# A change to a kernel

A Trainium2 kernel in raw Bass. Each change is traced through the code before it is run; then its result is given, and at the end why.

## The inputs

The reference program's inputs, by name, type and shape:

~~~text
x: float32 [2, 512, 128]
cond_1024: float32 [2, 128]
L0_cond_weight: float32 [128, 128]
L0_attn_w_qkv: float32 [384, 128]
L0_attn_w_out: float32 [128, 128]
L0_cond2_W_router: float32 [8, 256]
L0_cond2_router_bias: float32 [8]
L0_cond2_s_w1: float32 [2, 256, 128]
L0_cond2_s_w3: float32 [2, 256, 128]
L0_cond2_s_w2: float32 [2, 128, 256]
L0_cond2_r_w1: float32 [8, 128, 128]
L0_cond2_r_w2: float32 [8, 128, 128]
L0_ffn_W1: float32 [128, 32]
L0_ffn_b1: float32 [32]
L0_ffn_W2: float32 [32, 8]
L0_ffn_b2: float32 [8]
L0_ffn_Wa: float32 [8, 128, 512]
L0_ffn_Wb: float32 [8, 512, 128]
~~~

## The kernel

This version passes the check below. Parts that the changes do not touch are left out, as marked.

~~~python
import numpy as np
from contextlib import ExitStack
import concourse.bass as bass
from concourse import mybir
ALU = mybir.AluOpType
ACT = mybir.ActivationFunctionType
AX = mybir.AxisListType
F32 = mybir.dt.float32
F32R = mybir.dt.float32r
BF16 = mybir.dt.bfloat16
U32 = mybir.dt.uint32
P = 128
B, S, D = 2, 512, 128
NT = B * S
H, HD = 16, 8
HG = 4
NG = H // HG
GROUPS = B * NG
KB = S // P
VC = 2 * HD
MXU = 12
STU = 6
BIG = -1.0e30
BANK = 512
EXPERTS, SHARED, HID_S, HID_R = 8, 2, 256, 128
ZONES, TOPZ, DFF, RH = 8, 3, 512, 32
MX_UNITS = [(0, (0, 1)), (0, (2, 3)), (1, (0, 1)), (1, (2, 3))] + \
           [(qb, (j,)) for qb in (2, 3) for j in range(HG)]
SH_UNITS = SHARED * HID_S // P
EXP_UNITS = SH_UNITS + EXPERTS
ZM = DFF // P
FFN_UNITS = TOPZ * ZM
E_TOTAL = B * EXP_UNITS
STEPS = B * TOPZ
UNITS = [u for b in range(B) for u in
         [("shared", b, i) for i in range(SH_UNITS)] + [("routed", b, e) for e in range(EXPERTS)]] + \
        [("zone", b, i) for b in range(B) for i in range(FFN_UNITS)]
N_UNITS = len(UNITS)
AHEAD = MXU + 9
ST_ORDER = [("project", 1, 0), ("project", 1, 1), ("exp", 0, 0), ("exp", 0, 1)]
for _n in range(GROUPS):
    ST_ORDER += [("exp", _n, 2), ("exp", _n, 3)] + ([("stack", 2 * _n + 2, 0)] if _n in (1, 2) else [])
    ST_ORDER += [("exp", _n, 4), ("exp", _n, 5)] + ([("stack", 2 * _n + 3, 0)] if _n in (1, 2) else [])
    ST_ORDER += [("exp", _n + 1, 0), ("exp", _n + 1, 1)] if _n + 1 < GROUPS else []
RING = 3
LO_POOL = range(EXP_UNITS + SH_UNITS)
LAG = 3
ZSLOTS = 4
UP_COLS = SHARED * 2 * HID_S + EXPERTS * HID_R
DN_COLS = (SH_UNITS + EXPERTS) * D
C_SEL, C_ID, C_MASK, C_ONE, C_END = 0, 512, 640, 768, 769
W_OUT, W_R, W_RT, W_RB, W_IOTA, W_Z1, W_Z2, W_B1, W_B2 = 0, 128, 136, 168, 176, 184, 216, 224, 225
W_END = W_B2 + ZONES
def f32_of(ap):
    return ap.bitcast(F32)
def spread(units, others):
    total = sum(c for c, _ in others)
    order, done, k = [], 0.0, 0
    for cost, what in others:
        while k < len(units) and done >= k * total / len(units):
            order.append(units[k])
            k += 1
        order.append(what)
        done += cost
    return order + units[k:]
def program(nc, io, scratch, out):
    ctx = ExitStack()
    with ctx:
        def sb(name, shape, dt=F32):
            return ctx.enter_context(nc.sbuf_tensor("t_" + name, shape, dt))
        def sem(name):
            return ctx.enter_context(nc.semaphore(name))
        psum = ctx.enter_context(nc.psum_tensor("psum", [P, 8, BANK], F32))
        MX, ST, PV, QM = psum[:, 0:2, :], psum[:, 2:6, :], psum[:, 6, :], psum[:, 7, :]
        OUT, MISC = psum[:, 7, :], psum[:, 6, :]
# ... lines 76 to 92 left out
        q_pad = [sb(f"q_pad{s}", [P, HG, S], F32R) for s in range(2)]
# ... lines 94 to 114 left out
        rope_c, rope_s = [raw[:, at + B * S:at + B * S + S], o_sb[1][:]], [packed_sum[:], packed_out[:]]
        roped = x1[:].rearrange("p (i t) -> p i t", i=2)
        qk_hi = dn_hi[:, 0:2 * S].rearrange("p (i t) -> p i t", i=2)
        qk_lo = dn_lo[:, 0:2 * S].rearrange("p (i t) -> p i t", i=2)
# ... lines 119 to 149 left out
        zexp = sb("zexp", [1, B, TOPZ])
        zsum = sb("zsum", [1, B])
        zinv = sb("zinv", [1, B])
        zw = sb("zw", [1, B, TOPZ])
        ones_row = sb("ones_row", [1, P])
        zw_all = sb("zw_all", [P, B, TOPZ])
        names = """
            ld_cond ld_x1 ld_proj ld_rot ld_const ld_raw ld_small ld_zones
            pads_early ys_ready sq_ready dsum_ready dvar_ready dinv_ready xs_ready cond_ready xc_ready
            qk_ready v_ready v_copied rope_ready roped_ready hi_ready lo_ready sel_zero pad0_zero pads_zero v_ones
            const_ready rep_ready rep_copied mx_full mx_reduced mhi_ready m_ready qm_full qm_copied st_full
            exp_done masked pv_full pv_copied packed
            temb_ready w_hi w_lo inv_ready onorm_ready proj_ready x1_ready x1_hi_ready x1_lo_ready
            ld_sele sele_zero sele_ready gates_zero logits expneg gate_step gate_ready gateT_full gateT_copied
            up_full act_done silu_done h_ready hi_done lo_done down_done x2_ready x2_hi_ready x2_lo_ready
            x12_ready z_hid z_tanh z_logit z_step z_diff z_exp z_w z_bc z_all a_hi b_hi a_lo b_lo y_ready stored_y
            euler_ready""".split()
        sems = {n: sem(n) for n in names}
        (ld_cond, ld_x1, ld_proj, ld_rot, ld_const, ld_raw, ld_small, ld_zones,
         pads_early, ys_ready, sq_ready, dsum_ready, dvar_ready, dinv_ready, xs_ready, cond_ready, xc_ready,
         qk_ready, v_ready, v_copied, rope_ready, roped_ready, hi_ready, lo_ready, sel_zero, pad0_zero, pads_zero,
         v_ones, const_ready, rep_ready, rep_copied, mx_full, mx_reduced, mhi_ready, m_ready, qm_full, qm_copied,
         st_full, exp_done, masked, pv_full, pv_copied, packed,
         temb_ready, w_hi, w_lo, inv_ready, onorm_ready, proj_ready, x1_ready, x1_hi_ready, x1_lo_ready,
         ld_sele, sele_zero, sele_ready, gates_zero, logits, expneg, gate_step, gate_ready, gateT_full, gateT_copied,
         up_full, act_done, silu_done, h_ready, hi_done, lo_done, down_done, x2_ready, x2_hi_ready, x2_lo_ready,
         x12_ready, z_hid, z_tanh, z_logit, z_step, z_diff, z_exp, z_w, z_bc, z_all, a_hi, b_hi, a_lo, b_lo, y_ready,
         stored_y, euler_ready) = (sems[n] for n in names)
        q_padded = [sem(f"q_padded{s}") for s in range(2)]
        k_padded = [sem(f"k_padded{s}") for s in range(2)]
        stored = [sem(f"stored{s}") for s in range(2)]
        block = ctx.enter_context(nc.Block())
        def cols(b):
            return slice(b * S, (b + 1) * S)
        def up_cols(kind, i):
            if kind == "shared":
                e, m = divmod(i, HID_S // P)
                return [(2 * e + t) * HID_S + m * P for t in range(2)]
            return [SHARED * 2 * HID_S + i * P]
        def dn_col(kind, i):
            return i * D if kind == "shared" else (SH_UNITS + i) * D
        chunks = [(up_hi, up_lo, c, c) for c in range(0, UP_COLS, S)] + \
                 [(dn_hi, dn_lo, c, UP_COLS + c) for c in range(0, DN_COLS, S)]
        def pair_of(i):
            r = i % RING
            return psum[:, 2 * r:2 * r + 2, :]
        def slot_of(*item):
            return 2 * (ST_ORDER.index(item) % 2)
        def run(extras, i):
            for what in extras.get(i, []):
                what()
        @block.sync
        def _(sp):
# ... lines 203 to 211 left out
            sp.dma_start(gate_rows[:], io["sel_e"]).then_inc(ld_sele, 16)
            def pad_q(n):
                s = n % 2
                sp.wait_ge(rep_copied, 2 * n + 1)
                if n >= 2:
                    sp.wait_ge(mx_full, (n - 1) * MXU)
                for j in range(HG):
                    q = slice(32 * j, 32 * j + 32)
                    sp.dma_start(f32_of(q_pad[s][q, j, :]), f32_of(stacked[q, 2 * n, :])).then_inc(q_padded[s], 16)
            def pad_k(n):
                s = n % 2
                sp.wait_ge(rep_copied, 2 * n + 2)
                if n >= 2:
                    sp.wait_ge(st_full, (n - 1) * STU)
                for j in range(HG):
                    q = slice(32 * j, 32 * j + 32)
                    sp.dma_start(f32_of(k_pad[s][q, j, :]), f32_of(stacked[q, 2 * n + 1, :])).then_inc(k_padded[s], 16)
            def store_sums(n):
                sp.wait_ge(pv_copied, n + 1)
                sp.dma_start(scratch[n], o_sb[n % 2][:]).then_inc(stored[n % 2], 16)
            sp.wait_ge(pad0_zero, 1)
            pad_q(0)
            sp.wait_ge(pads_zero, 1)
            pad_k(0)
            pad_q(1)
            pad_k(1)
            pad_q(2)
            for n in range(GROUPS):
                if n + 3 < GROUPS:
                    pad_q(n + 3)
                if n + 2 < GROUPS:
                    pad_k(n + 2)
                store_sums(n)
                if n == 0:
                    sp.wait_ge(v_ready, B)
                    sp.wait_ge(roped_ready, 2 * B)
                    sp.dma_start(raw[:], io["experts"]).then_inc(ld_raw, 16)
                if n % NG == NG - 1:
# ... lines 250 to 269 left out
        def _(pool):
            G = nc.gpsimd
# ... lines 272 to 274 left out
            last.then_inc(pads_early, 1)
            G.memset(f32_of(sel[:]), 0.0).then_inc(sel_zero, 1)
            G.memset(dexp[:], -0.5).then_inc(sq_ready, 1)
            pool.wait_ge(ld_cond, 48)
            G.tensor_tensor(w_cond_sq, w_cond, w_cond, ALU.mult).then_inc(sq_ready, 1)
            pool.wait_ge(sq_ready, 2)
            pool.wait_ge(dvar_ready, 1)
            G.tensor_tensor(dinv[:], dvar[:], dexp[:], ALU.pow).then_inc(dinv_ready, 1)
            G.memset(f32_of(k_pad[0][:]), 0.0)
            G.memset(v_all[:], 1.0).then_inc(v_ones, 1)
            G.memset(f32_of(q_pad[1][:]), 0.0)
            G.memset(f32_of(k_pad[1][:]), 0.0).then_inc(pads_zero, 1)
            G.memset(ones_row[:], 1.0)
            G.memset(euler[:], float(np.e)).then_inc(euler_ready, 1)
            def split_low(k):
                hi, lo, c, at_ = chunks[k]
                pool.wait_ge(w_hi, k + 1)
                if k == UP_COLS // S:
                    pool.wait_ge(rep_ready, 2 * GROUPS)
                G.tensor_tensor(lo[:, c:c + S], raw[:, at_:at_ + S], f32_of(hi[:, c:c + S]),
                                ALU.subtract).then_inc(w_lo, 1)
            for i in range(2):
                pool.wait_ge(rope_ready, 4 + 2 * i + 2)
                pool.wait_ge(lo_ready, 2)
                G.tensor_tensor(roped[:, i, :], rope_c[i], rope_s[i], ALU.add).then_inc(roped_ready, 1)
            for n in range(GROUPS):
                for c in range(3):
                    pool.wait_ge(exp_done, STU * n + 2 * c + 2)
                    for o in ((0,) if c < 2 else (0, 3 * P)):
                        tri = probs[n % 2][:, c, :, o:o + P]
                        last = G.affine_select(out=tri, in_=tri, compare_op=ALU.is_ge, fill=0.0, base=0,
                                               pattern=[[0, HG], [1, P]], channel_multiplier=-1)
                    last.then_inc(masked, 1)
                    if n == 0 and c < 2:
                        pool.wait_ge(hi_ready, 2 + c + 1)
                        pool.wait_ge(rep_ready, 2 * NG)
                        G.tensor_tensor(qk_lo[:, c, :], roped[:, c, :], f32_of(qk_hi[:, c, :]),
                                        ALU.subtract).then_inc(lo_ready, 1)
                    for k in SPLITS.get((n, c), []):
                        split_low(k)
                if n == 4:
                    pool.wait_ge(rep_ready, 2 * GROUPS)
                    G.memset(f32_of(sel_e), 0.0).then_inc(sele_zero, 1)
                if n == GROUPS - 2:
                    for b in range(B):
                        pool.wait_ge(mx_full, GROUPS * MXU)
                        G.memset(f32_of(gates_t[b]), 0.0).then_inc(gates_zero, 1)
            for i in LO_POOL:
                pool.wait_ge(hi_done, i + 1)
                if i >= RING:
                    pool.wait_ge(down_done, i - RING + 1)
                G.tensor_tensor(h_lo[i % RING], hidden[i % RING], f32_of(h_hi[i % RING]),
                                ALU.subtract).then_inc(lo_done, 1)
            for b in range(B):
                pool.wait_ge(x1_ready, b + 1)
                pool.wait_ge(x2_ready, b + 1)
                G.tensor_tensor(x12[:, b, :], x1[:, cols(b)], x2[:, b, :], ALU.add).then_inc(x12_ready, 1)
                pool.wait_ge(z_diff, b + 1)
                G.tensor_tensor(zexp[:, b, :], euler[0:1, 0, 0:TOPZ], zdiff[:, b, :], ALU.pow).then_inc(z_exp, 1)
                for k in range(TOPZ):
                    z = b * TOPZ + k
                    w = zone_w[z % ZSLOTS]
                    zone = G.value_load(zidx[0:1, b, k:k + 1], min_val=0, max_val=ZONES - 1)
                    pool.wait_ge(a_hi, z + 1)
                    G.tensor_tensor(w[:, 1, :], zone_a[:, bass.ds(zone, 1), :], f32_of(w[:, 0, :]),
                                    ALU.subtract).then_inc(a_lo, 1)
                    pool.wait_ge(z_all, b + 1)
                    G.tensor_tensor(w[:, 2, :], zone_b[:, bass.ds(zone, 1), :],
                                    zw_all[:, b, k:k + 1].broadcast_to([P, DFF]), ALU.mult).then_inc(b_hi, 1)
        @block.vector
        def _(dve):
            V = nc.vector
            V.memset(f32_of(q_pad[0][:]), 0.0).then_inc(pad0_zero, 1)
            dve.wait_ge(ld_cond, 48)
            V.tensor_scalar(ys[:], cond[:], float(np.float32(1.0) / np.sqrt(np.float32(D))), None,
# ... lines 350 to 353 left out
            dve.wait_ge(dsum_ready, 1)
            V.tensor_scalar(dvar[:], QM[:, 0:B], 1e-8, None, ALU.add).then_inc(dvar_ready, 1)
            dve.wait_ge(dinv_ready, 1)
            def modulate(b):
                dve.wait_ge(cond_ready, b + 1)
                V.tensor_scalar(xc[:, b, :], PV, dinv[:, b:b + 1], None, ALU.mult).then_inc(xc_ready, 1)
            def rotate(b, i):
                dve.wait_ge(qk_ready, 2 * b + i + 1)
                if b:
                    dve.wait_ge(roped_ready, i + 1)
                V.tensor_tensor(rope_c[i], ST[:, 2 * i, :], cos_t, ALU.mult).then_inc(rope_ready, 1)
                V.tensor_tensor(rope_s[i], ST[:, 2 * i + 1, :], sin_t, ALU.mult).then_inc(rope_ready, 1)
            def reduce_max(n, u):
                s = n % 2
                qb, heads = MX_UNITS[u]
                width = P * (qb + 1)
                dve.wait_ge(mx_full, MXU * n + u + 1)
                for i, j in enumerate(heads):
                    scores = MX[:, u % 2, i * 2 * P:i * 2 * P + width]
                    last = V.tensor_tensor_reduce(scores, scores,
                                                  causal[:, S - width:S], 1.0, 3 * BIG, ALU.add, ALU.max,
                                                  row_max[s][:, qb, j:j + 1])
                last.then_inc(mx_reduced, 1)
            def place_max(n):
                s = n % 2
                dve.wait_ge(mx_reduced, MXU * (n + 1))
                if n >= 2:
                    dve.wait_ge(qm_full, n - 1)
                else:
                    dve.wait_ge(pads_early, 1)
                V.tensor_scalar(max_pad[s][:, :, :, 0], row_max[s][:], -1.0, None, ALU.mult).then_inc(mhi_ready, 1)
                dve.wait_ge(mhi_ready, n + 1)
                V.scalar_tensor_tensor(max_pad[s][:, :, :, 1], row_max[s][:], -1.0, max_pad[s][:, :, :, 0],
                                       ALU.mult, ALU.subtract).then_inc(m_ready, 1)
            def normalise(b, part, parts):
                c = slice(part * S // parts, (part + 1) * S // parts)
                dve.wait_ge(packed, 32 * (b + 1))
                done = b * P + (part + 1) * P // parts
                V.reciprocal(packed_sum[:, c], packed_sum[:, c]).then_inc(inv_ready, P // parts)
                if part == parts - 1:
                    dve.wait_ge(inv_ready, done)
                    V.tensor_tensor(packed_out[:], packed_out[:], packed_sum[:], ALU.mult).then_inc(onorm_ready, 1)
            def residual(b):
                dve.wait_ge(proj_ready, b + 1)
                bank = psum[:, 0, :] if b == 0 else MISC
                V.tensor_tensor(x1[:, cols(b)], bank, xT[:, cols(b)], ALU.add).then_inc(x1_ready, 1)
            def x1_low(b):
                dve.wait_ge(x1_hi_ready, b + 1)
                V.tensor_tensor(x1_lo[:, b, :], x1[:, cols(b)], f32_of(x1_hi[:, b, :]),
                                ALU.subtract).then_inc(x1_lo_ready, 1)
            steps = [0]
            def step(ins):
                steps[0] += 1
                ins.then_inc(gate_step, 1)
                dve.wait_ge(gate_step, steps[0])
# ... lines 409 to 448 left out
            def zstep(ins):
                zsteps[0] += 1
                ins.then_inc(z_step, 1)
                dve.wait_ge(z_step, zsteps[0])
            def choose_zones(b):
                dve.wait_ge(z_logit, b + 1)
                zstep(V.tensor_tensor(zl[:, b, :], MISC[0:1, 72:80], small[0:1, W_B2:W_B2 + ZONES], ALU.add))
                zstep(V.max(ztop[:, b, :], zl[:, b, :]))
                V.max_index(zidx[:, b, :], ztop[:, b, :], zl[:, b, :])
                V.tensor_scalar(zdiff[:, b, :], ztop[:, b, 0:TOPZ], ztop[:, b, 0:1], None,
                                ALU.subtract).then_inc(z_diff, 1)
            def weigh_zones(b):
                dve.wait_ge(z_exp, b + 1)
                zstep(V.tensor_reduce(zsum[:, b:b + 1], zexp[:, b, :], AX.X, ALU.add))
                zstep(V.reciprocal(zinv[:, b:b + 1], zsum[:, b:b + 1]))
                V.tensor_scalar(zw[:, b, :], zexp[:, b, :], zinv[:, b:b + 1], None, ALU.mult).then_inc(z_w, 1)
            def spread_weights(b):
                dve.wait_ge(z_bc, b + 1)
                V.tensor_copy(zw_all[:, b, :], MISC[:, 80:80 + TOPZ]).then_inc(z_all, 1)
            def zone_b_low(z):
                b, k = divmod(z, TOPZ)
                w = zone_w[z % ZSLOTS]
                dve.wait_ge(z_diff, b + 1)
                zone = V.value_load(zidx[0:1, b, k:k + 1], min_val=0, max_val=ZONES - 1)
                dve.wait_ge(b_hi, z + 1)
                V.scalar_tensor_tensor(w[:, 3, :], zone_b[:, bass.ds(zone, 1), :], zw_all[:, b, k:k + 1],
                                       f32_of(w[:, 2, :]), ALU.mult, ALU.subtract).then_inc(b_lo, 1)
# ... lines 476 to 496 left out
            def hidden_lo(i):
                r = i % RING
                src_ = act_out[r] if UNITS[i][0] == "zone" else hidden[r]
                if i in LO_POOL:
                    return
                dve.wait_ge(hi_done, i + 1)
                if i == LO_POOL.stop:
                    dve.wait_ge(lo_done, i)
                if i >= RING:
                    dve.wait_ge(down_done, i - RING + 1)
                V.tensor_tensor(h_lo[r], src_, f32_of(h_hi[r]), ALU.subtract).then_inc(lo_done, 1)
            def x2_low(b):
                dve.wait_ge(x2_hi_ready, b + 1)
                V.tensor_tensor(x2_lo[:, b, :], x2[:, b, :], f32_of(x2_hi[:, b, :]),
                                ALU.subtract).then_inc(x2_lo_ready, 1)
            def add_residual(b):
                dve.wait_ge(down_done, E_TOTAL + (b + 1) * FFN_UNITS)
                dve.wait_ge(x12_ready, b + 1)
                V.tensor_tensor(y[:, b, :], OUT, x12[:, b, :], ALU.add).then_inc(y_ready, 1)
            modulate(0)
            dve.wait_ge(ld_rot, 16)
            rotate(0, 0)
            dve.wait_ge(rope_ready, 2)
            V.tensor_tensor(roped[:, 0, :], rope_c[0], rope_s[0], ALU.add).then_inc(roped_ready, 1)
            rotate(0, 1)
            dve.wait_ge(hi_ready, 1)
            V.tensor_tensor(qk_lo[:, 0, :], roped[:, 0, :], f32_of(qk_hi[:, 0, :]), ALU.subtract).then_inc(lo_ready, 1)
            dve.wait_ge(rope_ready, 4)
            V.tensor_tensor(roped[:, 1, :], rope_c[1], rope_s[1], ALU.add).then_inc(roped_ready, 1)
            dve.wait_ge(ld_x1, 16)
            V.tensor_scalar(xs[:, 1, :], xT[:, cols(1)], ys[:, 1:2], None, ALU.mult).then_inc(xs_ready, 1)
            dve.wait_ge(hi_ready, 2)
            V.tensor_tensor(qk_lo[:, 1, :], roped[:, 1, :], f32_of(qk_hi[:, 1, :]), ALU.subtract).then_inc(lo_ready, 1)
            modulate(1)
            for k in range(GROUPS * MXU):
                reduce_max(k // MXU, k % MXU)
                if k in (10, 14):
                    rotate(1, (k - 10) // 4)
                if k % MXU == MXU - 1:
                    place_max(k // MXU)
                if k in NORM_AT:
                    normalise(0, NORM_AT.index(k), len(NORM_AT))
            dve.wait_ge(ld_small, 16)
            dve.wait_ge(mx_reduced, GROUPS * MXU)
            for b in range(B):
                V.tensor_copy(temb[:, b, :], cond[:, b:b + 1].broadcast_to([P, P])).then_inc(temb_ready, 1)
            residual(0)
# ... lines 544 to 567 left out
        def _(act):
            A = nc.scalar
            act.wait_ge(ld_const, 16)
            act.wait_ge(sel_zero, 1)
            A.copy(one_col[:], consts[:, C_ONE:C_ONE + 1])
            for g in range(NG):
                q = slice(32 * g, 32 * g + 32)
                A.copy(sel[q, g, :, :], consts[q, C_SEL:C_ID].rearrange("p (t m) -> p t m", t=4))
            A.copy(ident_b[:], consts[:, C_ID:C_MASK])
            A.copy(causal[:, S - P:S], consts[:, C_MASK:C_ONE]).then_inc(const_ready, 1)
            def take_hi(b, i):
                act.wait_ge(roped_ready, 2 * b + i + 1)
                if b:
                    act.wait_ge(rep_ready, 2 * NG)
                A.copy(qk_hi[:, i, :], roped[:, i, :]).then_inc(hi_ready, 1)
            def copy_v(b):
                act.wait_ge(v_ready, b + 1)
                if b == 0:
                    act.wait_ge(v_ones, 1)
                v_cols = v_all[:, 0:GROUPS * KB * HG * VC].rearrange("p (n k j c) -> p n k j c", n=GROUPS, k=KB, j=HG)
                for kb in range(KB):
                    A.copy(v_cols[:, b * NG:(b + 1) * NG, kb, :, 0:HD],
                           QM[:, kb * P:(kb + 1) * P].rearrange("p (g j d) -> p g j d", g=NG, j=HG)
                           ).then_inc(v_copied, 1)
            def copy_stacked(w):
                i = w % 2
                act.wait_ge(rep_ready, w + 1)
                bank = ST[:, w % 4 if w < 2 * NG else slot_of("stack", w // 2, 0) + i, :]
                if i == 0:
                    A.copy(stacked[:, w, :], bank).then_inc(rep_copied, 1)
                else:
                    A.activation(stacked[:, w, :], bank, ACT.Identity, bias=one_col[:]).then_inc(rep_copied, 1)
            def exp(n, u):
                s = n % 2
                c, h2 = divmod(u, 2)
                act.wait_ge(st_full, STU * n + u + 1)
                if n >= 2 and u == 0:
                    act.wait_ge(pv_full, n - 1)
                w = (BANK, 3 * P, BANK)[c]
                A.activation(probs[s][:, c, 2 * h2:2 * h2 + 2, 0:w],
                             ST[:, slot_of("exp", n, u):slot_of("exp", n, u) + 2, 0:w], ACT.Exp,
                             scale=float(1.0 / np.sqrt(np.float32(HD)))).then_inc(exp_done, 1)
            def copy_qm(n):
                act.wait_ge(qm_full, n + 1)
                A.copy(q_mov[:, n % 2, :], QM).then_inc(qm_copied, 1)
            def copy_pv(n):
                act.wait_ge(pv_full, n + 1)
                if n >= 2:
                    act.wait_ge(stored[n % 2], 16 * (n // 2))
                A.copy(o_sb[n % 2][:], PV).then_inc(pv_copied, 1)
            def x1_high(b):
                act.wait_ge(x1_ready, b + 1)
                A.copy(x1_hi[:, b, :], x1[:, cols(b)]).then_inc(x1_hi_ready, 1)
            def activate(i):
                kind, b, w = UNITS[i]
# ... lines 623 to 638 left out
            def hidden_hi(i):
                r = i % RING
                if UNITS[i][0] == "zone":
                    src_ = act_out[r]
                    act.wait_ge(act_done, i + 1)
                else:
                    src_ = hidden[r]
                    act.wait_ge(h_ready, i + 1)
                if i >= RING:
                    act.wait_ge(down_done, i - RING + 1)
                    act.wait_ge(lo_done, i - RING + 1)
                A.copy(h_hi[r], src_).then_inc(hi_done, 1)
            def gates_t_copy(b):
                act.wait_ge(gateT_full, b + 1)
                act.wait_ge(gates_zero, B)
                A.copy(gates_t[b][0:2 * EXPERTS, :], psum[0:2 * EXPERTS, 7 - b, :]).then_inc(gateT_copied, 1)
            def finish_experts(b):
                act.wait_ge(down_done, EXP_UNITS * (b + 1))
                A.activation(x2[:, b, :], OUT, ACT.Identity, scale=1.0 / 16.0,
                             accum_out=pooled[:, b:b + 1]).then_inc(x2_ready, 1)
                act.wait_ge(x2_ready, b + 1)
                A.copy(x2_hi[:, b, :], x2[:, b, :]).then_inc(x2_hi_ready, 1)
            def zone_a_high(z):
                b, k = divmod(z, TOPZ)
                act.wait_ge(z_diff, b + 1)
                zone = A.value_load(zidx[0:1, b, k:k + 1], min_val=0, max_val=ZONES - 1)
                if z == 0:
                    act.wait_ge(ld_zones, 16 * 4)
                if z >= ZSLOTS:
                    act.wait_ge(down_done, E_TOTAL + ZM * (z - ZSLOTS + 1))
                A.copy(zone_w[z % ZSLOTS][:, 0, :], zone_a[:, bass.ds(zone, 1), :]).then_inc(a_hi, 1)
            def router_tanh(b):
                act.wait_ge(z_hid, b + 1)
                A.activation(hid[:, b:b + 1], MISC[0:RH, 64:65], ACT.Tanh, scale=1.0 / S,
                             bias=small[0:RH, W_B1:W_B1 + 1]).then_inc(z_tanh, 1)
            def exp_of_minus_logits(b):
                act.wait_ge(logits, b + 1)
                bank = psum[:, 1, 0:KB * EXPERTS] if b == 0 else MISC[:, 0:KB * EXPERTS]
                A.activation(e_neg[:, b], bank.rearrange("p (t e) -> p t e", t=KB), ACT.Exp,
                             scale=-1.0).then_inc(expneg, 1)
            def split_high(k):
                hi, lo, c, at_ = chunks[k]
                if k == 0:
                    act.wait_ge(ld_raw, 16)
                if k == UP_COLS // S:
                    act.wait_ge(rep_ready, 2 * GROUPS)
                A.copy(hi[:, c:c + S], raw[:, at_:at_ + S]).then_inc(w_hi, 1)
            take_hi(0, 0)
            copy_stacked(0)
            take_hi(0, 1)
            copy_stacked(1)
            A.copy(ident_r[:], consts[:, C_ID:C_MASK]).then_inc(const_ready, 1)
            copy_stacked(2)
            copy_stacked(3)
            copy_v(0)
            for w in range(4, 2 * NG):
                copy_stacked(w)
            copy_qm(0)
            exp(0, 0)
            exp(0, 1)
            take_hi(1, 0)
            take_hi(1, 1)
            for n in range(GROUPS):
                exp(n, 2)
                if n:
                    copy_pv(n - 1)
                if n == GROUPS - 1:
                    exp_of_minus_logits(0)
                for k in SPLITS.get((n, 0), []):
                    split_high(k)
                exp(n, 3)
                if n in (1, 2):
                    copy_stacked(4 * n + 4)
                    copy_stacked(4 * n + 5)
                exp(n, 4)
                if n + 1 < GROUPS:
                    copy_qm(n + 1)
# ... lines 716 to 755 left out
        def _(pe):
            T = nc.tensor
# ... lines 758 to 764 left out
            def modulate(b):
                pe.wait_ge(xs_ready, b + 1)
                if b:
                    pe.wait_ge(xc_ready, b)
                T.matmul(PV, w_cond, xs[:, b, :], start=True, stop=True).then_inc(cond_ready, 1)
            def wait_slot(*item):
                k = ST_ORDER.index(item)
                if k < 2:
                    pe.wait_ge(rep_copied, 2 * NG)
                    return
                kind, n, u = ST_ORDER[k - 2]
                if kind == "exp":
                    pe.wait_ge(exp_done, STU * n + u + 1)
                elif kind == "project":
                    pe.wait_ge(rope_ready, 4 + 2 * (u + 1))
                else:
                    pe.wait_ge(rep_copied, 2 * (n + 1))
            def project(b, i):
                pe.wait_ge(xc_ready, b + 1)
                if b == 0:
                    pe.wait_ge(ld_proj, 32)
                    at_ = 2 * i
                else:
                    wait_slot("project", 1, i)
                    at_ = slot_of("project", 1, i)
                T.matmul(ST[:, at_, :], w_qkv[:, i * D:(i + 1) * D], xc[:, b, :], start=True, stop=True)
                T.matmul(ST[:, at_ + 1, :], w_rot[:, i * D:(i + 1) * D], xc[:, b, :],
                         start=True, stop=True).then_inc(qk_ready, 1)
            def project_v(b):
                if b == 0:
                    pe.wait_ge(dvar_ready, 1)
                else:
                    pe.wait_ge(qm_copied, 2)
                for kb in range(KB):
                    last = T.matmul(QM[:, kb * P:(kb + 1) * P], xc[:, b, kb * P:(kb + 1) * P],
                                    w_qkv[:, 2 * D:3 * D], start=True, stop=True)
                last.then_inc(v_ready, 1)
            def stack(w):
                b, g, i = w // (2 * NG), w // 2 % NG, w % 2
                if w == 0:
                    pe.wait_ge(const_ready, 1)
                if w % (2 * NG) < 2:
                    pe.wait_ge(lo_ready, 2 * b + i + 1)
                if b == 0:
                    bank = ST[:, w % 4, :]
                    if w == 2:
                        pe.wait_ge(rope_ready, 4)
                    if w >= 4:
                        pe.wait_ge(rep_copied, w - 3)
                else:
                    bank = ST[:, slot_of("stack", w // 2, 0) + i, :]
                    if i == 0:
                        wait_slot("stack", w // 2, 0)
                T.matmul(bank, sel[:, g, 2 * i, :], qk_hi[:, i, :], start=True, stop=False)
                T.matmul(bank, sel[:, g, 2 * i + 1, :], qk_lo[:, i, :], start=False, stop=True).then_inc(rep_ready, 1)
            def scores_for_max(n, u):
                s = n % 2
                qb, heads = MX_UNITS[u]
                width = max(2 * P, P * (qb + 1))
                if u == 0:
                    pe.wait_ge(q_padded[s], 16 * HG * (n // 2 + 1))
                    pe.wait_ge(rep_copied, 2 * n + 2)
                if n or u > 1:
                    pe.wait_ge(mx_reduced, MXU * n + u - 1)
                for i, j in enumerate(heads):
                    o = MX[:, u % 2, i * 2 * P:i * 2 * P + width]
                    last = T.matmul(o, q_pad[s][:, j, qb * P:(qb + 1) * P], stacked[:, 2 * n + 1, 0:width],
                                    start=True, stop=True)
                last.then_inc(mx_full, 1)
            def lay_max_under_q(n):
                pe.wait_ge(m_ready, n + 1)
                if n == 0:
                    pe.wait_ge(v_copied, KB)
                    pe.wait_ge(const_ready, 2)
                else:
                    pe.wait_ge(qm_copied, n)
                if n == 2:
                    pe.wait_ge(v_copied, B * KB)
                T.matmul(QM, ident_r[:], stacked[:, 2 * n, :], start=True, stop=True)
                for qb in range(KB):
                    last = T.matmul(QM[:, qb * P:(qb + 1) * P],
                                    max_pad[n % 2][:, qb, :, :].rearrange("p j r -> p (j r)"), ident_b[:],
                                    start=False, stop=True, skip_group_check=True)
                last.then_inc(qm_full, 1)
            def scores_for_exp(n, u, i):
                s = n % 2
                c, h2 = divmod(u, 2)
                if i == 0:
                    if u == 0:
                        pe.wait_ge(qm_copied, n + 1)
                        pe.wait_ge(k_padded[s], 16 * HG * (n // 2 + 1))
                    wait_slot("exp", n, u)
                j = 2 * h2 + i
                bank = ST[:, slot_of("exp", n, u) + i, :]
                q = q_mov[:, s, :]
                if c == 0:
                    last = T.matmul(bank, k_pad[s][:, j, 0:P], q, start=True, stop=True)
                elif c == 1:
                    last = T.matmul(bank[:, 0:3 * P], k_pad[s][:, j, P:2 * P], q[:, P:S], start=True, stop=True)
                else:
                    T.matmul(bank[:, 0:2 * P], k_pad[s][:, j, 2 * P:3 * P], q[:, 2 * P:S], start=True, stop=True)
                    last = T.matmul(bank[:, 2 * P:S], k_pad[s][:, j, 3 * P:S], q[:, 2 * P:S], start=True, stop=True)
                if i == 1:
                    last.then_inc(st_full, 1)
            def weigh_v(n, kb, heads=range(HG)):
                c = min(kb, 2)
                if kb < 3 and heads[0] == 0:
                    pe.wait_ge(masked, 3 * n + c + 1)
                if kb == 0 and heads[0] == 0:
                    pe.wait_ge(v_copied, KB * (n // NG + 1))
                    if n:
                        pe.wait_ge(pv_copied, n)
# ... lines 877 to 884 left out
            modulate(0)
            project(0, 0)
            project(0, 1)
            stack(0)
            project_v(0)
            modulate(1)
            stack(1)
            stack(2)
            rest = {0: [lambda: stack(3)], 2: [lambda: stack(4)], 4: [lambda: stack(5)], 6: [lambda: stack(6)],
                    7: [lambda: stack(7)], 10: [lambda: project(1, 0)], 13: [lambda: lay_max_under_q(0)],
                    14: [lambda: project(1, 1)]}
            for u, k in ((0, 16), (1, 18)):
                rest[k] = [lambda u=u, i=i: scores_for_exp(0, u, i) for i in range(2)]
            for k in range(AHEAD):
                scores_for_max(k // MXU, k % MXU)
                run(rest, k)
            def project_out(b):
                pe.wait_ge(onorm_ready, b + 1)
                pe.wait_ge(ld_small, 16)
                if b == 0:
                    pe.wait_ge(mx_reduced, GROUPS * MXU)
                T.matmul(psum[:, 0, :] if b == 0 else MISC, small[:, W_OUT:W_OUT + D], packed_out[:],
                         start=True, stop=True).then_inc(proj_ready, 1)
            def route_experts(b):
                pe.wait_ge(temb_ready, B)
                pe.wait_ge(x1_ready, b + 1)
                bank = psum[:, 1, :] if b == 0 else MISC
                T.matmul(bank[:, 0:KB * EXPERTS], temb[:, b, :], small[:, W_RT:W_RB], start=True, stop=True)
                for t in range(KB):
                    last = T.matmul(bank[:, t * EXPERTS:(t + 1) * EXPERTS],
                                    x1[:, b * S + t * P:b * S + (t + 1) * P], small[:, W_R:W_RT],
                                    start=False, stop=True, skip_group_check=True)
                last.then_inc(logits, 1)
            def three(o, hi, lo, x_hi, x_lo, start, stop):
                T.matmul(o, hi, x_hi, start=start, stop=False)
                T.matmul(o, lo, x_hi, start=False, stop=False)
                return T.matmul(o, hi, x_lo, start=False, stop=stop)
            def up(i):
                kind, b, w = UNITS[i]
                r = i % RING
                if i == 0:
                    pe.wait_ge(expneg, 1)
                    pe.wait_ge(w_lo, (UP_COLS + DN_COLS) // S)
                elif i < RING:
                    pe.wait_ge(exp_done, GROUPS * STU)
                else:
                    if UNITS[i - RING][0] != "zone":
                        pe.wait_ge(h_ready, i - RING + 1)
                    else:
                        pe.wait_ge(act_done, i - RING + 1)
                if kind == "zone":
                    z, m = b * TOPZ + w // ZM, w % ZM
                    if w == 0:
                        pe.wait_ge(x2_lo_ready, b + 1)
                    if m == 0:
                        pe.wait_ge(a_lo, z + 1)
                    c = slice(m * P, (m + 1) * P)
                    zw_ = zone_w[z % ZSLOTS]
                    last = three(pair_of(i)[:, 0, :], zw_[:, 0, c], zw_[:, 1, c], x2_hi[:, b, :], x2_lo[:, b, :], True, True)
                else:
                    if w == 0 and kind == "shared":
                        pe.wait_ge(x1_lo_ready, b + 1)
                    for t, c in enumerate(up_cols(kind, w)):
                        last = three(pair_of(i)[:, t, :], up_hi[:, c:c + P], up_lo[:, c:c + P],
                                     x1_hi[:, b, :], x1_lo[:, b, :], True, True)
                    if kind == "routed":
                        if w == 0:
                            pe.wait_ge(gateT_copied, b + 1)
                            pe.wait_ge(sele_ready, 1)
                        last = T.matmul(pair_of(i)[:, 1, :], sel_e[:, w, :], gates_t[b], start=True, stop=True)
                last.then_inc(up_full, 1)
            def down(i):
                kind, b, w = UNITS[i]
                r = i % RING
                pe.wait_ge(lo_done, i + 1)
                first = w == 0 and kind != "routed"
                final = i + 1 == N_UNITS or (UNITS[i + 1][2] == 0 and UNITS[i + 1][0] != "routed")
                if first:
                    if i == 0:
                        pe.wait_ge(gateT_copied, 1)
                    elif kind == "shared":
                        pe.wait_ge(x2_ready, b)
                    elif b == 0:
                        pe.wait_ge(x2_ready, B)
                    else:
                        pe.wait_ge(y_ready, b)
                if kind == "zone":
                    z, m = b * TOPZ + w // ZM, w % ZM
                    c = slice(m * P, (m + 1) * P)
                    hi, lo = zone_w[z % ZSLOTS][:, 2, c], zone_w[z % ZSLOTS][:, 3, c]
                    if m == 0:
                        pe.wait_ge(b_lo, z + 1)
                else:
                    c = dn_col(kind, w)
                    hi, lo = dn_hi[:, c:c + D], dn_lo[:, c:c + D]
                three(OUT, hi, lo, h_hi[r], h_lo[r], first, final).then_inc(down_done, 1)
            def transpose_gates(b):
                pe.wait_ge(gate_ready, b + 1)
                if b == 0:
                    pe.wait_ge(qm_copied, GROUPS)
                pe.wait_ge(expneg, b + 1)
                for t in range(KB):
                    last = T.transpose(psum[:, 7 - b, :][0:2 * EXPERTS, t * P:(t + 1) * P], gate_hl[:, b, t, :],
                                       f32_of(ident_r[:]))
                last.then_inc(gateT_full, 1)
            def zone_hidden(b):
                pe.wait_ge(x2_ready, b + 1)
                if b == 0:
                    pe.wait_ge(gateT_copied, B)
                else:
                    pe.wait_ge(z_all, b)
                T.matmul(MISC[0:RH, 64:65], small[:, W_Z1:W_Z1 + RH], pooled[:, b:b + 1],
                         start=True, stop=True).then_inc(z_hid, 1)
            def zone_logits(b):
                pe.wait_ge(z_tanh, b + 1)
                T.matmul(MISC[0:1, 72:80], hid[:, b:b + 1], small[0:RH, W_Z2:W_Z2 + ZONES],
                         start=True, stop=True).then_inc(z_logit, 1)
            def zone_spread(b):
                pe.wait_ge(z_w, b + 1)
                T.matmul(MISC[:, 80:80 + TOPZ], ones_row[:], zw[:, b, :], start=True, stop=True).then_inc(z_bc, 1)
            for n in range(GROUPS):
                def ex(n_, u):
                    cost = (0.21, 0.16, 0.21)[u // 2]
                    return [(cost, lambda i=i: scores_for_exp(n_, u, i)) for i in range(2)] if n_ < GROUPS else []
                def pv(n_, kb, half=None):
                    heads = range(HG) if half is None else range(2 * half, 2 * half + 2)
                    cost = (0.9, 0.7, 0.5, 0.25)[kb] * len(heads) / HG
                    return [(cost, lambda: weigh_v(n_, kb, heads))] if n_ >= 0 else []
                def pair(k):
                    g = 2 * n + 2 + k
                    return [(0.43, lambda w=2 * g + i: stack(w)) for i in range(2)] if n in (1, 2) else []
                def only(m, cost, what):
                    return [(cost, what)] if n == m else []
# ... lines 1018 to 1032 left out
            extras = {3: [lambda: transpose_gates(0)], 9: [lambda: project_out(1)], 11: [lambda: route_experts(1)],
                      16: [lambda: transpose_gates(1)]}
            for b in range(B):
                o = EXP_UNITS * (b + 1) + b
                for at, what in ((4, zone_hidden), (6, zone_logits), (9, zone_spread)):
                    extras.setdefault(o + at, []).append(lambda b=b, what=what: what(b))
            for i in range(1, N_UNITS + LAG):
                run(extras, i)
                if i < N_UNITS:
                    up(i)
                if i >= LAG:
                    down(i - LAG)
WARM = 10
NORM_AT = range(80, 96, 2)
SPLITS = {(2, 0): [0], (2, 2): [1], (3, 0): [2], (3, 2): [3], (4, 0): [4], (4, 2): [5], (5, 0): [6]}
def host_constants():
    pattern = np.zeros((4, 32, P), np.float32)
    for j in range(HG):
        for d in range(HD):
            src = j * HD + d
            for t, blocks in enumerate(((1, 2), (3,), (1, 3), (2,))):
                for r in blocks:
                    pattern[t, src, 32 * j + HD * r + d] = 1.0
    consts = np.zeros((P, C_END), np.float32)
    consts[:, C_SEL:C_ID] = np.tile(pattern.transpose(1, 0, 2).reshape(32, 4 * P), (4, 1))
    consts[:, C_ID:C_MASK] = np.eye(P, dtype=np.float32)
    k, q = np.mgrid[0:P, 0:P]
    consts[:, C_MASK:C_ONE] = np.where(k > q, np.float32(BIG), np.float32(0.0)).T
    consts[:, C_ONE] = np.isin(np.arange(P) % 32, (0, 1))
    sel_e = np.zeros((2 * EXPERTS, EXPERTS * P), np.float32)
    for e in range(EXPERTS):
        sel_e[[e, EXPERTS + e], e * P:(e + 1) * P] = 1.0
    half = HD // 2
    inv = (1.0 / np.power(np.float32(10000.0), np.arange(half, dtype=np.float32) / np.float32(half))).astype(np.float32)
    ang = (np.arange(S, dtype=np.float32)[:, None] * inv[None, :]).astype(np.float64)
    cos = np.cos(ang).astype(np.float32).T
    sin = np.sin(ang).astype(np.float32).T
    cos = np.tile(np.concatenate([cos, cos]), (H, 1))
    sin = np.tile(np.concatenate([-sin, sin]), (H, 1))
    return consts, sel_e, np.concatenate([cos, sin], axis=1)
def swapped(w):
    return w.reshape(-1, 2, HD // 2, D)[:, ::-1].reshape(-1, D)
def laid_out(inputs):
# ... lines 1076 to 1082 left out
    small[:, W_RT:W_RB] = np.tile(wr[:, D:2 * D].T, (1, KB))
# ... lines 1084 to 1101 left out
def kernel(**inputs):
    import concourse.bacc as bacc
    from concourse.bass_utils import run_bass_kernel_spmd
    nc = bacc.Bacc("TRN2", target_bir_lowering=False, num_devices=1)
    arrays = laid_out(inputs)
    io = {n: nc.dram_tensor("in_" + n, a.shape, F32, kind="ExternalInput").ap() for n, a in arrays.items()}
    scratch = nc.dram_tensor("scratch", (GROUPS, P, S), F32, kind="Internal").ap()
    out = nc.dram_tensor("out_0_dram", (D, NT), F32, kind="ExternalOutput").ap()
    program(nc, io, scratch, out)
    r = run_bass_kernel_spmd(nc, [{"in_" + n: a for n, a in arrays.items()}], core_ids=[0])
    return np.ascontiguousarray(r.results[0]["out_0_dram"].T).reshape(B, S, D)
~~~

## The check

Each version is built for the chip and then run in the instruction-level simulator with its race detector on. The run must end, and the outputs must be finite and agree with the reference within bounds. A version can fail by a data race, a semaphore race, a deadlock, NaN or inf, wrong values, a read of memory that it has not written, or a refusal by the build. The simulator fills memory that was never written with NaN and refuses most reads of bytes that still belong to an earlier tile. The race detector takes semaphore waits and drains, with what follows from them, as order. Queue order serves between TensorE's matmuls and transposes, except in the row-tile case below; on another engine it does not order a compute instruction's write after an earlier compute instruction's read, whatever the distance. It also counts as data races, when nothing orders them, two engines on one PSUM bank and 32-partition quadrant, reads included; two matmuls from different row tiles of one tiling mode into one bank and quadrant; and two Pool instructions in which different Q7 cores both read or both write the same 16 partitions, the cores being counted from each operand's start partition. A wait on an engine's compute instruction covers its earlier compute instructions. Most reads of SBUF or PSUM bytes last written under another tensor's name are refused, padding included.

## Change 1, to the kernel above

~~~diff
--- before.py
+++ after.py
@@ -37,7 +37,7 @@
         [("zone", b, i) for b in range(B) for i in range(FFN_UNITS)]
 N_UNITS = len(UNITS)
 AHEAD = MXU + 9
-ST_ORDER = [("project", 1, 0), ("project", 1, 1), ("exp", 0, 0), ("exp", 0, 1)]
+ST_ORDER = [("exp", 0, 0), ("exp", 0, 1), ("project", 1, 0), ("project", 1, 1)]
 for _n in range(GROUPS):
     ST_ORDER += [("exp", _n, 2), ("exp", _n, 3)] + ([("stack", 2 * _n + 2, 0)] if _n in (1, 2) else [])
     ST_ORDER += [("exp", _n, 4), ("exp", _n, 5)] + ([("stack", 2 * _n + 3, 0)] if _n in (1, 2) else [])
@@ -156,7 +156,7 @@
         names = """
             ld_cond ld_x1 ld_proj ld_rot ld_const ld_raw ld_small ld_zones
             pads_early ys_ready sq_ready dsum_ready dvar_ready dinv_ready xs_ready cond_ready xc_ready
-            qk_ready v_ready v_copied rope_ready roped_ready hi_ready lo_ready sel_zero pad0_zero pads_zero v_ones
+            qk_ready v_ready v_copied rope_ready roped_ready hi_ready lo_ready sel_zero pad0_zero pads_zero q0_placed v_ones
             const_ready rep_ready rep_copied mx_full mx_reduced mhi_ready m_ready qm_full qm_copied st_full
             exp_done masked pv_full pv_copied packed
             temb_ready w_hi w_lo inv_ready onorm_ready proj_ready x1_ready x1_hi_ready x1_lo_ready
@@ -167,7 +167,7 @@
         sems = {n: sem(n) for n in names}
         (ld_cond, ld_x1, ld_proj, ld_rot, ld_const, ld_raw, ld_small, ld_zones,
          pads_early, ys_ready, sq_ready, dsum_ready, dvar_ready, dinv_ready, xs_ready, cond_ready, xc_ready,
-         qk_ready, v_ready, v_copied, rope_ready, roped_ready, hi_ready, lo_ready, sel_zero, pad0_zero, pads_zero,
+         qk_ready, v_ready, v_copied, rope_ready, roped_ready, hi_ready, lo_ready, sel_zero, pad0_zero, pads_zero, q0_placed,
          v_ones, const_ready, rep_ready, rep_copied, mx_full, mx_reduced, mhi_ready, m_ready, qm_full, qm_copied,
          st_full, exp_done, masked, pv_full, pv_copied, packed,
          temb_ready, w_hi, w_lo, inv_ready, onorm_ready, proj_ready, x1_ready, x1_hi_ready, x1_lo_ready,
@@ -229,8 +229,6 @@
             def store_sums(n):
                 sp.wait_ge(pv_copied, n + 1)
                 sp.dma_start(scratch[n], o_sb[n % 2][:]).then_inc(stored[n % 2], 16)
-            sp.wait_ge(pad0_zero, 1)
-            pad_q(0)
             sp.wait_ge(pads_zero, 1)
             pad_k(0)
             pad_q(1)
@@ -293,10 +291,6 @@
                     pool.wait_ge(rep_ready, 2 * GROUPS)
                 G.tensor_tensor(lo[:, c:c + S], raw[:, at_:at_ + S], f32_of(hi[:, c:c + S]),
                                 ALU.subtract).then_inc(w_lo, 1)
-            for i in range(2):
-                pool.wait_ge(rope_ready, 4 + 2 * i + 2)
-                pool.wait_ge(lo_ready, 2)
-                G.tensor_tensor(roped[:, i, :], rope_c[i], rope_s[i], ALU.add).then_inc(roped_ready, 1)
             for n in range(GROUPS):
                 for c in range(3):
                     pool.wait_ge(exp_done, STU * n + 2 * c + 2)
@@ -306,9 +300,13 @@
                                                pattern=[[0, HG], [1, P]], channel_multiplier=-1)
                     last.then_inc(masked, 1)
                     if n == 0 and c < 2:
-                        pool.wait_ge(hi_ready, 2 + c + 1)
+                        pool.wait_ge(rope_ready, 4 + 2 * c + 2)
+                        pool.wait_ge(lo_ready, 2)
+                        G.tensor_tensor(roped[:, c, :], rope_c[c], rope_s[c], ALU.add).then_inc(roped_ready, 1)
+                    if n == 0 and c:
+                        pool.wait_ge(hi_ready, 2 + c)
                         pool.wait_ge(rep_ready, 2 * NG)
-                        G.tensor_tensor(qk_lo[:, c, :], roped[:, c, :], f32_of(qk_hi[:, c, :]),
+                        G.tensor_tensor(qk_lo[:, c - 1, :], roped[:, c - 1, :], f32_of(qk_hi[:, c - 1, :]),
                                         ALU.subtract).then_inc(lo_ready, 1)
                     for k in SPLITS.get((n, c), []):
                         split_low(k)
@@ -530,8 +528,8 @@
             modulate(1)
             for k in range(GROUPS * MXU):
                 reduce_max(k // MXU, k % MXU)
-                if k in (10, 14):
-                    rotate(1, (k - 10) // 4)
+                if k in (17, 20):
+                    rotate(1, (k - 17) // 3)
                 if k % MXU == MXU - 1:
                     place_max(k // MXU)
                 if k in NORM_AT:
@@ -684,9 +682,14 @@
                     act.wait_ge(rep_ready, 2 * GROUPS)
                 A.copy(hi[:, c:c + S], raw[:, at_:at_ + S]).then_inc(w_hi, 1)
             take_hi(0, 0)
+            take_hi(0, 1)
+            act.wait_ge(rep_ready, 1)
+            act.wait_ge(pad0_zero, 1)
+            for j in range(HG):
+                q = slice(32 * j, 32 * j + 32)
+                A.copy(q_pad[0][q, j, :], ST[q, 0, :]).then_inc(q0_placed, 1)
+            copy_stacked(1)
             copy_stacked(0)
-            take_hi(0, 1)
-            copy_stacked(1)
             A.copy(ident_r[:], consts[:, C_ID:C_MASK]).then_inc(const_ready, 1)
             copy_stacked(2)
             copy_stacked(3)
@@ -696,10 +699,12 @@
             copy_qm(0)
             exp(0, 0)
             exp(0, 1)
-            take_hi(1, 0)
-            take_hi(1, 1)
             for n in range(GROUPS):
+                if n == 0:
+                    take_hi(1, 0)
                 exp(n, 2)
+                if n == 0:
+                    take_hi(1, 1)
                 if n:
                     copy_pv(n - 1)
                 if n == GROUPS - 1:
@@ -810,7 +815,7 @@
                     if w == 2:
                         pe.wait_ge(rope_ready, 4)
                     if w >= 4:
-                        pe.wait_ge(rep_copied, w - 3)
+                        pe.wait_ge(rep_copied, max(w - 3, 2))
                 else:
                     bank = ST[:, slot_of("stack", w // 2, 0) + i, :]
                     if i == 0:
@@ -822,8 +827,11 @@
                 qb, heads = MX_UNITS[u]
                 width = max(2 * P, P * (qb + 1))
                 if u == 0:
-                    pe.wait_ge(q_padded[s], 16 * HG * (n // 2 + 1))
-                    pe.wait_ge(rep_copied, 2 * n + 2)
+                    if n == 0:
+                        pe.wait_ge(q0_placed, HG)
+                    else:
+                        pe.wait_ge(q_padded[s], 16 * HG * ((n + 1) // 2))
+                    pe.wait_ge(rep_copied, 2 * n + 2 if n else 1)
                 if n or u > 1:
                     pe.wait_ge(mx_reduced, MXU * n + u - 1)
                 for i, j in enumerate(heads):
@@ -891,9 +899,9 @@
             stack(1)
             stack(2)
             rest = {0: [lambda: stack(3)], 2: [lambda: stack(4)], 4: [lambda: stack(5)], 6: [lambda: stack(6)],
-                    7: [lambda: stack(7)], 10: [lambda: project(1, 0)], 13: [lambda: lay_max_under_q(0)],
-                    14: [lambda: project(1, 1)]}
-            for u, k in ((0, 16), (1, 18)):
+                    8: [lambda: stack(7)], 13: [lambda: lay_max_under_q(0)],
+                    16: [lambda: project(1, 0)], 19: [lambda: project(1, 1)]}
+            for u, k in ((0, 14), (1, 15)):
                 rest[k] = [lambda u=u, i=i: scores_for_exp(0, u, i) for i in range(2)]
             for k in range(AHEAD):
                 scores_for_max(k // MXU, k % MXU)
@@ -1042,7 +1050,7 @@
                     up(i)
                 if i >= LAG:
                     down(i - LAG)
-WARM = 10
+WARM = 6
 NORM_AT = range(80, 96, 2)
 SPLITS = {(2, 0): [0], (2, 2): [1], (3, 0): [2], (3, 2): [3], (4, 0): [4], (4, 2): [5], (5, 0): [6]}
 def host_constants():
~~~

### Trace

1. Hunks in order.
 - `ST_ORDER`: the two exp items of group 0 go ahead of the two project items (PSUM banks 2 to 5, seen as ST 0 to 3).
 - New semaphore `q0_placed`, in both name lists.
 - SP: `wait_ge(pad0_zero, 1)` and `pad_q(0)` removed.
 - Pool: the add loop that writes `roped` for batch 1 is removed from before the group loop and put into it, after the masks of group 0; the `qk_lo` subtraction shifts by one c.
 - DVE: `rotate(1, i)` moves from k = 10, 14 to k = 17, 20.
 - ACT start: `take_hi(0, 1)` earlier, four copies from ST 0 into `q_pad[0]`, `copy_stacked(1)` before `copy_stacked(0)`.
 - ACT group loop: `take_hi(1, 0)` before `exp(0, 2)`, `take_hi(1, 1)` after it.
 - PE: `max(w - 3, 2)` in `stack`; new waits in `scores_for_max`; `rest` rearranged; `WARM` 10 to 6.

2. Names. `q0_placed` stands between `pads_zero` and `v_ones` in the string and also in the tuple. The tuple is unpacked from `sems[n] for n in names`, so every name keeps its own semaphore.

3. ST slots. With the new order, exp(0,0) has index 0 and slot 0, exp(0,1) slot 2, project(1,0) index 2 and slot 0, project(1,1) slot 2. `rotate` reads `ST[:, 2 * i, :]` and `ST[:, 2 * i + 1, :]`, that is ST 0, 1 and then ST 2, 3, which agrees. Waits: exp(0,0) and exp(0,1) take `rep_copied` >= 8; project(1,0) takes `exp_done` >= 1; project(1,1) takes `exp_done` >= 2; exp(0,2) takes `rope_ready` >= 6; exp(0,3) takes `rope_ready` >= 8. Each covers the last reader of its banks.

4. Does the direct fill of `q_pad[0]` race? ACT waits `rep_ready` 1 (stack(0) wrote ST 0) and `pad0_zero` 1 (DVE memset finished). Source and destination both start at partition 32j, and ScalarE may read PSUM. Other PE writes into ST near that time are stack(1) in ST 1, stack(2) in ST 2 and stack(3) in ST 3. The Trainium skill's PSUM page counts collisions by bank and quadrant, and these are different banks. ST 0 is next written by stack(4), which waits `rep_copied` >= max(1, 2) = 2. Both ACT reads of ST 0 precede that second increment. stack(5) takes 2 as well, stack(6) 3, stack(7) 4, each covering the copy that frees the bank.

5. Swapped copies. After the swap `rep_copied` = 1 means `stacked[:, 1, :]` is ready. `scores_for_max(0, 0)` waits `q0_placed` 4 and `rep_copied` 1, and reads exactly `q_pad[0]` and `stacked[:, 1]`. `pad_k(0)` waits 2 and reads `stacked` 1. `lay_max_under_q(0)` reads `stacked[:, 0]` under `v_copied` 4, incremented by later ACT instructions. `copy_stacked(1)` reads `one_col`, written by ACT long before; the chain `const_ready` to stack(0) to `rep_ready` orders it.

6. q_padded counts without `pad_q(0)`. Slot 1: n = 1, 3, 5 want 64, 128, 192 from pads 1, 3, 5. Slot 0: n = 2, 4, 6 give (n + 1) // 2 = 1, 2, 3, so 64, 128, 192 from pads 2, 4, 6. `pad_q(2)` overwrites `q_pad[0]` after `mx_full` 12, whose matmuls themselves waited for `q0_placed`, so write after write and write after read are both ordered. The removed `pad0_zero` wait on SP is replaced by that same chain.

7. Start-up liveness. ACT `take_hi(0, 1)` needs `roped_ready` 2. DVE raises it after `hi_ready` 1 (from `take_hi(0, 0)`) and `rope_ready` 4, which comes from project(0,1). PE issues that before stack(0). No cycle there.

8. PE run with AHEAD = 21. k = 13 lays the maxima under group 0, needing `m_ready` 1 from `place_max(0)` after k = 11. k = 14 and 15 issue exp(0,0) and exp(0,1); ACT reaches them after copies 4 to 7 and `copy_qm(0)`. k = 16 issues project(1,0) after `exp_done` 1, giving `qk_ready` 3. DVE after k = 17 does `rotate(1, 0)`, `rope_ready` 6. k = 19 issues project(1,1) after `exp_done` 2, and `rotate(1, 1)` after k = 20 brings `rope_ready` 8. PE's scores 20 wait `mx_reduced` 19, met before that rotate. All of it advances.

9. Batch 1 on Pool and ACT, counted by hand. `roped_ready` is 2 from DVE.
 - Pool (n=0, c=0): `wait_ge(exp_done, STU * n + 2 * c + 2)` is 2, met. Masks, `masked` 1. Then `rope_ready` 6, `lo_ready` 2, the add into `roped[:, 0, :]`, `roped_ready` 3. The c-guard skips `qk_lo`.
 - ACT: `exp(0, 0)`, `exp(0, 1)` done, `exp_done` 2. `take_hi(1, 0)` waits `roped_ready` 2*1 + 0 + 1 = 3 and `rep_ready` 8; met. `hi_ready` 3.
 - ACT `exp(0, 2)`: `st_full` 3, produced by PE after `rope_ready` 6. `exp_done` 3.
 - ACT `take_hi(1, 1)`: waits `roped_ready` 2*1 + 1 + 1 = 4.

10. Who brings `roped_ready` to 4? Only Pool's add at c = 1. At the head of that trip stands `pool.wait_ge(exp_done, ...)` with 0 + 2*1 + 2 = 4. The fourth increment of `exp_done` is that of `exp(0, 3)`, which ACT issues after `take_hi(1, 1)`: the printed order is `exp(n, 2)`, `take_hi(1, 1)`, then further on `exp(n, 3)`.
 So ACT waits for `roped_ready` 4 held by Pool, and Pool waits for `exp_done` 4 held by ACT. Both queues are in order, so neither wait can be bypassed.

11. Could another increment break the ring? The printed `roped_ready` increments are two on DVE and the one in Pool's c loop under `n == 0 and c < 2`. The only printed `exp_done` increment is in `exp`. Before the change the adds stood ahead of the group loop, independent of `exp_done`, so the ring did not exist. The left-out ACT lines 716 to 755 come after `exp(n, 3)` in program order and cannot run first.

12. Remaining places. Pool's write of `roped[:, 0, :]` after DVE's and ACT's reads is ordered by `lo_ready` 2, since DVE waited for `hi_ready` before each subtraction. `take_hi(1, 0)` overwrites `qk_hi` after `rep_ready` 8, past all stacks of batch 0. The use of `WARM` lies in left-out lines and is not guessed at; no race is found before the stop.

13. Weighing. The ring of step 10 depends on no timing: it is met in group 0 on every schedule. The placements of steps 4 to 6 close. Forecast: the run stops with ACT at `take_hi(1, 1)` with `roped_ready` at 3 and Pool at the c = 1 mask with `exp_done` at 3, a deadlock.

Verdict before the run: it deadlocks (chance of passing: 3 in 100).

### Result

The version deadlocked.

~~~text
DeadlockException: Deadlock detected!
simulate(): machine quiescent with 42 timeline(s) still parked — deadlock:
  core 0 I-1324: parked on SemWait { wait: SyncWait { sync_type: semaphore, id: 121, ant_name: Some("roped_ready"), wait_mode: sem_ge_imm, wait_value: Some(4), wait_reg: None }, receive_overhead_ns: 4 }
  core 0 I-2119: parked on SemWait { wait: SyncWait { sync_type: semaphore, id: 139, ant_name: Some("exp_done"), wait_mode: sem_ge_imm, wait_value: Some(4), wait_reg: None }, receive_overhead_ns: 29 }
  core 0 I-213: parked on SemWait { wait: SyncWait { sync_type: semaphore, id: 139, ant_name: Some("exp_done"), wait_mode: sem_ge_imm, wait_value: Some(4), wait_reg: None }, receive_overhead_ns: 35 }
[cut]
~~~

## Trying a fix

Step 10 found this fault: I-1324, parked on `roped_ready` 4, fits ACT's `take_hi(1, 1)`; one `exp_done` 4 line is Pool's c = 1 wait. The other's owner is unnamed, and the message is cut. `exp(n, 3)` must precede `take_hi(1, 1)`; Pool's adds stay put.

~~~diff
--- before.py
+++ after.py
@@ -704,6 +704,4 @@
                     take_hi(1, 0)
                 exp(n, 2)
-                if n == 0:
-                    take_hi(1, 1)
                 if n:
                     copy_pv(n - 1)
@@ -713,4 +711,6 @@
                     split_high(k)
                 exp(n, 3)
+                if n == 0:
+                    take_hi(1, 1)
                 if n in (1, 2):
                     copy_stacked(4 * n + 4)
~~~

`exp(0, 3)` needs only `st_full` 4, behind `rope_ready` 8 from DVE. It raises `exp_done` to 4, Pool adds and raises `roped_ready` to 4, and `take_hi(1, 1)` raises `hi_ready` to 4. Pool asks for that at c = 2, after `exp_done` 6, which ACT reaches afterwards. `stack(8)` and `stack(9)` want `lo_ready` 3 and 4 only in group 1. No count or allocation changes. The risk is a hidden race, or left-out lines that use `WARM`. Chance of passing: 86 in 100.

The patched version passed the check.

The run confirms that moving `take_hi(1, 1)` behind `exp(0, 3)` cures the deadlock; it tested no hunk alone, and the patched version was not run on a chip. The patch adds no wait and gives up the place of `take_hi(1, 1)` before `exp(0, 3)`. "`exp(n, 3)` must precede `take_hi(1, 1)`" holds only while Pool's second add stays at c = 1: that add could instead move into the c = 0 trip.

## Why change 1 failed

The deciding rule comes from the code's own counts on two in-order engine streams: a wait can never be met when the increment it needs stands behind a wait that itself needs an increment queued after the first wait. Before the change both adds stood ahead of Pool's whole group loop, so no `exp_done` wait of Pool stood before them. The Trainium skill's page on debugging hangs lists unsatisfiable semaphore waits as a cause of hangs, so a chip would hang too (not run).

The trace in hindsight. The forecast of a deadlock was right. Steps 9 and 10 decided it, and step 11 ruled out another printed source of either count. The stop values in step 13, both at 3, agree with the printed waits for 4. The patched version keeps the direct fill of `q_pad[0]`, the swapped copies and the `q_padded` counts of steps 4 to 6, so its pass agrees with their closing in the simulator. `WARM` in step 12 was left open for its unprinted use; it stays at 6 in the patched version and did not cause the stop.

To carry over. When work is moved behind a wait on another engine, check, trip by trip in a loop, that the increment for that wait does not depend, directly or through further engines, on a wait for the moved work.
